# A change to a kernel

A Trainium2 kernel in Tile for eight cores. Each change is traced through the code before it is run; then its result is given, and at the end why.

## The inputs

From the reference program:

~~~python
kernel_name = 'mk_seq_preln_d2_jaxref_r8_5289cd'
~~~

The reference program's inputs, by name, type and shape, before any split over the cores:

~~~text
L0_attn_x: bfloat16 [8, 512, 256]
L0_attn_Wq: bfloat16 [256, 256]
L0_attn_bq: bfloat16 [256]
L0_attn_Wk: bfloat16 [256, 256]
L0_attn_bk: bfloat16 [256]
L0_attn_Wv: bfloat16 [256, 256]
L0_attn_bv: bfloat16 [256]
L0_attn_Wo: bfloat16 [256, 256]
L0_attn_bo: bfloat16 [256]
L0_ffn_Wr: bfloat16 [16, 256]
L0_ffn_bias: bfloat16 [16]
L0_ffn_Wg: bfloat16 [16, 256, 128]
L0_ffn_Wu: bfloat16 [16, 256, 128]
L0_ffn_Wd: bfloat16 [16, 128, 256]
L0_ffn_sWg: bfloat16 [256, 128]
L0_ffn_sWu: bfloat16 [256, 128]
L0_ffn_sWd: bfloat16 [128, 256]
L1_attn_W_attn: bfloat16 [256, 768]
L1_attn_b_attn: bfloat16 [768]
L1_attn_W_proj: bfloat16 [256, 256]
L1_attn_b_proj: bfloat16 [256]
L1_ffn_gate_weight: bfloat16 [32, 256]
L1_ffn_gate_up_proj: bfloat16 [32, 192, 256]
L1_ffn_down_proj: bfloat16 [32, 256, 96]
~~~

## The kernel

This version passes the check below.

~~~python
import numpy as np
import ml_dtypes
import concourse.bass as bass
import concourse.tile as tile
from concourse import mybir
BF = mybir.dt.bfloat16
HF = mybir.dt.float16
F32 = mybir.dt.float32
ALU = mybir.AluOpType
ACTF = mybir.ActivationFunctionType
AX = mybir.AxisListType
P = 128
D = 256
S = 512
H = 16
NCORES = 8
CH = 256
NCH = 2
HALL = [list(range(8))]
def input_shard_spec():
    c8 = ("core_a", "core_b", "hbm")
    return {
        "L0_attn_x": (c8, None, None),
        "L1_ffn_gate_up_proj": (c8, None, None),
        "L1_ffn_down_proj": (c8, None, None),
    }
NSUB = 14
ZMIN = 3e-4
FILL = 0.6
PM = 1.8
LATE = {"a01": 0.0, "m00": 0.05, "a10": 0.1, "m01": 0.1, "a11": 0.2, "m10": 0.3}
def _constants():
    hf = np.float16
    ident = np.eye(P, dtype=np.float32).astype(hf)
    sel = np.zeros((32, 4, P), np.float32)
    for m in range(4):
        for p in range(P):
            sel[(m * P + p) // 96, m, p] = 1.0
    identb = np.eye(P, dtype=np.float32).astype(ml_dtypes.bfloat16)
    tok = np.arange(S)
    posk = np.zeros((P, S), np.float32)
    poskd = np.zeros((P, S), np.float32)
    posq = np.zeros((4, P, S), np.float32)
    slopes = 2.0 ** (-0.5 * np.arange(1, H + 1))
    hi = slopes.astype(hf).astype(np.float64)
    lo = (slopes - hi).astype(hf).astype(np.float64)
    thr = [-(-(r + 1) * P // NSUB) for r in range(NSUB - 1)]
    loc = tok % P
    sub = sum((loc >= t).astype(np.int64) for t in thr)
    for j in range(4):
        b = 32 * j + 16
        posk[b + 0] = tok
        posk[b + 1] = tok
        posk[b + 2] = 1.0
        for r in range(NSUB - 1):
            poskd[b + 3 + r] = loc >= thr[r]
        for g in range(4):
            h = 4 * g + j
            posq[g, b + 0] = hi[h]
            posq[g, b + 1] = lo[h]
            posq[g, b + 2] = -slopes[h] * tok - (1.0 + 4.5 * slopes[h])
            for r in range(NSUB - 1):
                posq[g, b + 3 + r] = np.where(sub == r, -30000.0, 0.0)
    posq = np.ascontiguousarray(posq.transpose(1, 0, 2))
    posk2 = np.ascontiguousarray(np.stack([posk, poskd], axis=1))
    return ident, identb, posk2.astype(hf), posq.astype(hf), sel.astype(hf)
class K:
    pass
def kernel(tc, ins, outs):
    nc = tc.nc
    out = outs[0]
    x_in = ins["L0_attn_x"]
    ident_np, identb_np, posk_np, posq_np, sel_np = _constants()
    c_ident = nc.inline_tensor(ident_np, name="c_ident")
    c_identb = nc.inline_tensor(identb_np, name="c_identb")
    c_posk = nc.inline_tensor(posk_np, name="c_posk")
    c_sel = nc.inline_tensor(sel_np, name="c_sel")
    c_posq = nc.inline_tensor(posq_np, name="c_posq")
    scr = [[nc.dram_tensor(f"scr_{l}_{c}", [16 if l == 0 else 32, CH], HF) for c in range(NCH)] for l in range(2)]
    from contextlib import ExitStack, nullcontext
    with ExitStack() as es:
        cp = es.enter_context(tc.tile_pool(name="const", bufs=1))
        wk = es.enter_context(tc.tile_pool(name="work", bufs=3))
        bg = es.enter_context(tc.tile_pool(name="big", bufs=2))
        pt_pool = es.enter_context(tc.tile_pool(name="ptp", bufs=16))
        psp = es.enter_context(tc.psum_pool(name="ps", bufs=1))
        pvp = es.enter_context(tc.psum_pool(name="pvp", bufs=1))
        yp = es.enter_context(tc.psum_pool(name="yp", bufs=1))
        class PS:
            def tile(self, shape, dt, name, tag):
                return psp.tile(shape, dt, name=name, tag=tag, bufs=4 if tag == "mo" else 2)
        ps = PS()
        def const(shape, dt, name):
            return cp.tile(shape, dt, name=name, tag=name)
        xb = const([P, 4, D], BF, "xb")
        xv = x_in[0].rearrange("(t p) d -> p t d", p=P)
        nc.sync.dma_start(out=xb[:, 0:2, :], in_=xv[:, 0:2, :])
        def load_sq(name, ap, eng):
            t = const([P, 2, D], BF, name) if name not in ("wq0", "wk0") else wk.tile([P, 2, D], BF, name=name, tag="th")
            eng.dma_start(out=t[:], in_=ap.rearrange("(p k) n -> p k n", k=2))
            return t
        def row(name, ap, n, eng):
            t = const([1, n], BF, name)
            eng.dma_start(out=t[:], in_=ap.unsqueeze(0))
            return t
        def row_bc(name, ap, n, eng):
            t = const([P, n], BF, name)
            eng.dma_start(out=t[:], in_=ap.partition_broadcast(P))
            return t
        wk0 = load_sq("wk0", ins["L0_attn_Wk"][:, :], nc.scalar)
        wq0 = load_sq("wq0", ins["L0_attn_Wq"][:, :], nc.sync)
        ident = const([P, P], HF, "ident")
        nc.scalar.dma_start(out=ident[:], in_=c_ident[:, :])
        bq0 = row("bq0", ins["L0_attn_bq"][:], D, nc.sync)
        posk = const([P, 2, S], HF, "posk")
        posq = const([P, 4, S], HF, "posq")
        nc.sync.dma_start(out=posk[:], in_=c_posk[:, :, :])
        nc.sync.dma_start(out=posq[:, :, 0:CH], in_=c_posq[:, :, 0:CH])
        wv0 = load_sq("wv0", ins["L0_attn_Wv"][:, :], nc.sync)
        bv0 = row_bc("bv0", ins["L0_attn_bv"][:], D, nc.sync)
        nc.sync.dma_start(out=xb[:, 2:4, :], in_=xv[:, 2:4, :])
        nc.sync.dma_start(out=posq[:, :, CH:S], in_=c_posq[:, :, CH:S])
        gu = ins["L1_ffn_gate_up_proj"]
        prep = bg.tile([P, 4608], BF, name="prep", tag="big")
        gnat = prep[:, 0:1536].rearrange("p (a c h) -> p a c h", a=2, c=3)
        segs = []
        for i3 in range(3):
            f0 = i3 * P
            while f0 < (i3 + 1) * P:
                e = f0 // 96
                n = min((e + 1) * 96, (i3 + 1) * P) - f0
                segs.append((i3, f0 - i3 * P, e, f0 - e * 96, n))
                f0 += n
        identb = const([P, P], BF, "identb")
        nc.sync.dma_start(out=identb[:], in_=c_identb[:, :])
        for (i3, p0, e, i0, n) in segs:
            nc.sync.dma_start(out=gnat[p0:p0 + n, :, i3, :], in_=gu[e].rearrange("(two i) h -> i two h", two=2)[i0:i0 + n])
        dnat = prep[:, 1536:2304].rearrange("p (e k i) -> p e k i", e=4, k=2)
        nc.sync.dma_start(out=dnat, in_=ins["L1_ffn_down_proj"].rearrange("e (p k) i -> p e k i", k=2))
        bo0 = row_bc("bo0", ins["L0_attn_bo"][:], D, nc.sync)
        wo0 = load_sq("wo0", ins["L0_attn_Wo"][:, :], nc.sync)
        wr0n = const([16, D], BF, "wr0n")
        nc.sync.dma_start(out=wr0n[:], in_=ins["L0_ffn_Wr"][:, :])
        sel = const([32, 4, P], HF, "sel")
        nc.sync.dma_start(out=sel[:], in_=c_sel[:, :, :])
        rb0 = row_bc("rb0", ins["L0_ffn_bias"][:], 16, nc.sync)
        swg = const([P, 2, P], BF, "swg")
        nc.sync.dma_start(out=swg[:], in_=ins["L0_ffn_sWg"].rearrange("(p k) i -> p k i", k=2))
        swu = const([P, 2, P], BF, "swu")
        nc.sync.dma_start(out=swu[:], in_=ins["L0_ffn_sWu"].rearrange("(p k) i -> p k i", k=2))
        swd = const([P, D], BF, "swd")
        nc.sync.dma_start(out=swd[:], in_=ins["L0_ffn_sWd"][:, :])
        wg0 = const([P, 16, 2, P], BF, "wg0")
        wu0 = const([P, 16, 2, P], BF, "wu0")
        wd0 = const([P, 16, D], BF, "wd0")
        for a in range(0, 16, 4):
            nc.sync.dma_start(out=wg0[:, a:a + 4], in_=ins["L0_ffn_Wg"][a:a + 4].rearrange("e (p k) i -> p e k i", k=2))
            nc.sync.dma_start(out=wu0[:, a:a + 4], in_=ins["L0_ffn_Wu"][a:a + 4].rearrange("e (p k) i -> p e k i", k=2))
            nc.sync.dma_start(out=wd0[:, a:a + 4, :], in_=ins["L0_ffn_Wd"][a:a + 4].rearrange("e p h -> p e h"))
        wat = const([P, 2, 3 * D], BF, "wat")
        nc.sync.dma_start(out=wat[:], in_=ins["L1_attn_W_attn"].rearrange("(p k) n -> p k n", k=2))
        bat = row("bat", ins["L1_attn_b_attn"][:], 3 * D, nc.sync)
        bv1 = row_bc("bv1", ins["L1_attn_b_attn"][2 * D:3 * D], D, nc.sync)
        wo1 = load_sq("wo1", ins["L1_attn_W_proj"][:, :], nc.sync)
        bo1 = row_bc("bo1", ins["L1_attn_b_proj"][:], D, nc.sync)
        wr1n = const([32, D], BF, "wr1n")
        nc.sync.dma_start(out=wr1n[:], in_=ins["L1_ffn_gate_weight"][:, :])
        onesp = const([P, 1], BF, "onesp")
        nc.vector.memset(onesp[:], 1.0)
        ones1 = const([1, 1], BF, "ones1")
        nc.vector.memset(ones1[:], 1.0)
        shift1 = const([P, 1], F32, "shift1")
        nc.vector.memset(shift1[:], -2.0)
        mhalf = const([P, 2], F32, "mhalf")
        nc.vector.memset(mhalf[:], -0.5)
        def pad_weight(name, src, scale):
            t = wk.tile([P, 2, H, 32], BF, name=name, tag=name[:3], bufs=1)
            yield "V", 0.5
            nc.vector.memset(t[:].rearrange("p k h r -> p (k h r)").bitcast(F32), 0.0)
            for k in range(2):
                yield "V", 0.3
                nc.vector.tensor_scalar(out=t[:, k, :, 0:16], in0=src[:, k, :].rearrange("p (h r) -> p h r", r=16), scalar1=scale, scalar2=None, op0=ALU.mult)
            return t
        def pad_bias(name, src, scale):
            r = wk.tile([1, H, 32], BF, name=name + "_r", tag="brow", bufs=1)
            nc.vector.memset(r[:].rearrange("p h r -> p (h r)").bitcast(F32), 0.0)
            nc.vector.tensor_scalar(out=r[:, :, 0:16], in0=src.rearrange("p (h r) -> p h r", r=16), scalar1=scale, scalar2=None, op0=ALU.mult)
            yield "V", 0.5
            yield "T", 0.5, (("mo", 1),)
            pt = ps.tile([P, 4], F32, name="pb", tag="mo")
            for g in range(4):
                nc.tensor.matmul(pt[:, g:g + 1], lhsT=r[:, 4 * g:4 * g + 4, :], rhs=ones1[:], start=True, stop=True)
            t = const([P, 4], F32, name)
            yield "V", 0.2, (), ("mo",)
            nc.vector.tensor_copy(out=t[:], in_=pt[:])
            return t
        def transpose_small(name, src, e):
            t = const([P, 2, e], BF, name)
            yield "T", 0.3, (("mo", 1),)
            pt = ps.tile([P, 2, e], BF, name="tsm", tag="mo")
            for k in range(2):
                nc.tensor.transpose(pt[:, k, :], src[:, k::2], identb[0:e, 0:e])
            yield "V", 0.2, (), ("mo",)
            nc.vector.tensor_copy(out=t[:], in_=pt[:])
            return t
        L = [K(), K()]
        for l in range(2):
            c = L[l]
            c.l = l
            c.E = 16 if l == 0 else 32
            c.kT = const([P, 4, S], HF, f"kT{l}")
            c.kTd = const([P, 4, S], HF, "kTd") if l == 0 else c.kT
            c.va = const([P, 4, H, 17], HF, f"va{l}")
        qz = [const([P, 4, 4, CH], HF, f"qz{c}") for c in range(NCH)]
        def zero_qz(c):
            for g in range(4):
                nc.gpsimd.memset(qz[c][:, g].rearrange("p j n -> p (j n)").bitcast(F32), 0.0)
        zero_qz(0)
        xt = [const([P, D], F32, f"x{t}") for t in range(4)]
        zt = const([P, P], HF, "zt")
        nc.vector.memset(zt[:].bitcast(F32), 0.0)
        pvt = pvp.tile([P, H * 17 + P], F32, name="pvt", tag="pv")
        pvv = pvt[:, 0:H * 17].rearrange("p (h r) -> p h r", r=17)
        fl = pvt[:, H * 17:]
        def warm_up(n, start=False):
            for q in range(n):
                nc.tensor.matmul(fl, lhsT=zt[:, 0:P], rhs=zt[:, 0:P], start=start and q == 0, stop=True, skip_group_check=True)
        warm_up(48, True)
        def prep_attn(l, wk0=wk0, wq0=wq0):
            c = L[l]
            if l == 0:
                c.wq = yield from pad_weight("wqp0", wq0, 0.25)
                c.wk = yield from pad_weight("wkp0", wk0, 1.0)
                c.bq = yield from pad_bias("bqp0", bq0[:], 0.25)
                c.wv, c.bv, c.wo, c.bo = wv0[:], bv0, wo0, bo0
            else:
                c.wq = yield from pad_weight("wqp1", wat[:, :, 0:D], 0.25)
                c.wk = yield from pad_weight("wkp1", wat[:, :, D:2 * D], 1.0)
                c.bq = yield from pad_bias("bqp1", bat[:, 0:D], 0.25)
                c.wv, c.bv, c.wo, c.bo = wat[:, :, 2 * D:3 * D], bv1, wo1, bo1
            yield "V", 0.2
            nc.vector.memset(c.va[:, :, :, 16:17], 1.0)
        w1mine = prep[:, 2304:4608].rearrange("p (m n) -> p m n", m=3)
        w1 = const([P, NCORES, 3, 768], BF, "w1")
        def prep_moe1():
            for m in range(3):
                yield "T", 0.5, (("mo", 1),)
                pt = ps.tile([P, 2, 2, P], BF, name="wtp", tag="mo")
                for a in range(2):
                    for k in range(2):
                        nc.tensor.transpose(pt[:, a, k, :], gnat[:, a, m, k::2], identb[:])
                yield "A", 0.6, (), ("mo",)
                nc.scalar.activation(out=w1mine[:, m, 0:512], in_=pt[:].rearrange("p a k n -> p (a k n)"), func=ACTF.Copy)
                pk = wk.tile([P, 2, P], BF, name="pk", tag="pk")
                for (i3, p0, e, i0, n) in segs:
                    if i3 == m:
                        yield "V", 0.2
                        nc.vector.tensor_copy(out=pk[:, :, p0:p0 + n], in_=dnat[:, e, :, i0:i0 + n])
                yield "T", 0.3, (("mo", 1),)
                pt = ps.tile([P, 2, P], BF, name="wtp2", tag="mo")
                for k in range(2):
                    nc.tensor.transpose(pt[:, k, :], pk[:, k, :], identb[:])
                yield "V", 0.4, (), ("mo",)
                nc.vector.tensor_copy(out=w1mine[:, m, 512:768].rearrange("p (n k) -> p k n", k=2), in_=pt[:])
            yield "G", 0.5
            with tc.collective(replica_groups=HALL, shared_outs=[w1[:]], sems=1) as cc:
                (recv,) = cc.sems
                cc.remote_dma_broadcast_einops(w1[:].rearrange("p r m n -> p r (m n)"), w1mine.rearrange("p m n -> p (m n)"), remote_sem=recv, repeat="R p f -> S p R f")
                cc.wait_inc(recv, 16, acquire=[w1[:]])
        def layernorm(tag, srcs, pst):
            st = wk.tile([P, 2, 6], F32, name="st" + tag, tag="st" + tag[0])
            mv = wk.tile([P, 2, 2], F32, name="mv" + tag, tag="mv" + tag[0])
            rs = wk.tile([P, 2], F32, name="rs" + tag, tag="rs" + tag[0])
            xn = wk.tile([P, 2, D], HF, name="xn" + tag, tag="xn" + tag[0], bufs=1)
            xnT = wk.tile([P, 2, CH], HF, name="xnT" + tag, tag="xnT" + tag[0], bufs=2 if tag[0] == "m" else 1)
            for i in range(2):
                yield "V", 0.35
                nc.vector.bn_stats(out=st[:, i, :], in_=srcs[i])
                yield "V", 0.12
                nc.vector.bn_aggr(out=mv[:, i, :], in_=st[:, i, :])
            yield "V", 0.1
            nc.vector.tensor_scalar(out=rs[:], in0=mv[:, :, 1], scalar1=1e-5, scalar2=None, op0=ALU.add)
            yield "G", 0.2
            nc.gpsimd.tensor_tensor(out=rs[:], in0=rs[:], in1=mhalf[:], op=ALU.pow)
            for i in range(2):
                yield "V", 0.25
                nc.vector.tensor_scalar(out=xn[:, i, :], in0=srcs[i], scalar1=mv[:, i, 0:1], scalar2=rs[:, i:i + 1], op0=ALU.subtract, op1=ALU.mult)
            yield "T", 0.4, ((pst, 1),)
            pt = ps.tile([P, 2, CH], HF, name="xnp" + tag, tag=pst)
            for i in range(2):
                for k in range(2):
                    nc.tensor.transpose(pt[:, k, i * P:(i + 1) * P], xn[:, i, k::2], ident[:])
            yield "A", 0.5, (), (pst,)
            nc.scalar.copy(out=xnT[:], in_=pt[:])
            return xnT
        recs = const([P, 8, H], F32, "recs")
        def norm(pv, slot, pst):
            ctx = wk.tile([P, H, 16], HF, name="ctx", tag="ctx")
            yield "V", 0.12
            nc.vector.reciprocal(out=recs[:, slot, :], in_=pv[:, :, 16])
            yield "V", 0.4, (), (pst,)
            nc.vector.tensor_tensor(out=ctx[:], in0=pv[:, :, 0:16], in1=recs[:, slot, :].unsqueeze(2).broadcast_to([P, H, 16]), op=ALU.mult)
            return ctx
        def proj(c, t0, i, ctx):
            cT = wk.tile([P, 2, P], HF, name="cT", tag="cT")
            yield "T", 0.25, (("mo", 1),)
            pt = ps.tile([P, 2, P], HF, name="cTp", tag="mo")
            cf = ctx[:].rearrange("p h r -> p (h r)")
            for k in range(2):
                nc.tensor.transpose(pt[:, k, :], cf[:, k::2], ident[:])
            yield "A", 0.35, (), ("mo",)
            nc.scalar.copy(out=cT[:], in_=pt[:])
            yield "T", 0.25, (("mo", 1),)
            po = ps.tile([P, D], F32, name="po", tag="mo")
            for k in range(2):
                nc.tensor.matmul(po[:], lhsT=cT[:, k, :], rhs=c.wo[:, k, :], start=(k == 0), stop=(k == 1))
            yield "V", 0.35, (), ("mo",)
            nc.vector.tensor_tensor(out=xt[t0 + i][:], in0=po[:], in1=xt[t0 + i][:], op=ALU.add)
        def drain(gen):
            while True:
                try:
                    next(gen)
                except StopIteration as e:
                    return e.value
        def attn_max(l, ch):
            c = L[l]
            t0 = 2 * ch
            for i in range(2):
                nk = (t0 + i + 1) * P
                pv = pvv
                for h in range(H):
                    g, j = h // 4, h % 4
                    sp = ps.tile([P, 512], F32, name="scm", tag="ps")
                    nc.tensor.matmul(sp[:, 0:nk], lhsT=qz[ch][:, g, j, i * P:(i + 1) * P], rhs=c.kT[:, g, 0:nk], start=True, stop=True)
                    sc = wk.tile([P, 512], F32, name="scs", tag="qT", bufs=1)
                    nm = wk.tile([P, 1], F32, name="nm", tag="nm")
                    nc.vector.tensor_copy(out=sc[:, 0:nk], in_=sp[:, 0:nk])
                    nc.gpsimd.affine_select(out=sc[:, nk - P:nk], in_=sc[:, nk - P:nk], pattern=[[-1, P]], compare_op=ALU.is_ge, fill=-3e38, base=0, channel_multiplier=1)
                    nc.vector.tensor_reduce(out=nm[:], in_=sc[:, 0:nk], axis=AX.X, op=ALU.max, negate=True)
                    pq = pt_pool.tile([P, 512], HF, name="pq", tag="pT0")
                    nc.scalar.activation(out=pq[:, 0:nk], in_=sc[:, 0:nk], func=ACTF.Exp, bias=nm[:])
                    tp = ps.tile([P, 4, P], HF, name="tp", tag="mo")
                    for kt in range(t0 + i + 1):
                        nc.tensor.transpose(tp[:, kt, :], pq[:, kt * P:(kt + 1) * P], ident[:])
                    pT = pt_pool.tile([P, 4, P], HF, name="pTm", tag="pT0")
                    nc.scalar.copy(out=pT[:, 0:t0 + i + 1, :], in_=tp[:, 0:t0 + i + 1, :])
                    for kt in range(t0 + i + 1):
                        nc.tensor.matmul(pv[:, h, :], lhsT=pT[:, kt, :], rhs=c.va[:, kt, h, :], start=(kt == 0), stop=(kt == t0 + i))
                drain(proj(c, t0, i, drain(norm(pv, 4 * l + t0 + i, "pv"))))
        def qkv(l, ch, pst):
            c = L[l]
            t0 = 2 * ch
            q0 = ch * CH
            srcs = [xb[:, t0 + i, :] if l == 0 else xt[t0 + i][:] for i in range(2)]
            nm = f"{l}{ch}"
            cx = K()
            def ln():
                cx.xnT = yield from layernorm("a" + nm, srcs, pst)
                cx.qT = wk.tile([P, 4, CH], HF, name="qT", tag="qT", bufs=1)
            def qk(g, which):
                w = (c.wk, c.wq)[which]
                yield "T", 0.26 if l else 0.4, ((pst, 1),)
                pt = ps.tile([P, CH], F32, name="qk", tag=pst)
                for k in range(2):
                    nc.tensor.matmul(pt[:], lhsT=w[:, k, 4 * g:4 * g + 4, :], rhs=cx.xnT[:, k, :], start=(k == 0), stop=(k == 1 and l == 1))
                if l == 0:
                    nc.tensor.matmul(pt[:], lhsT=ident[:], rhs=posk[:, 0, q0:q0 + CH] if which == 0 else posq[:, g, q0:q0 + CH], start=False, stop=True)
                if which == 0:
                    o = c.kT[:, g, q0:q0 + CH]
                    if g % 2 == 0:
                        yield "A", 0.36, (), (pst,)
                        nc.scalar.activation(out=o, in_=pt[:], func=ACTF.Copy)
                    else:
                        yield "V", 0.36, (), (pst,)
                        nc.vector.tensor_copy(out=o, in_=pt[:])
                    if l == 0:
                        yield ("G", 0.6) if g and ch == 0 else ("V", 0.22)
                        (nc.gpsimd if g and ch == 0 else nc.vector).tensor_tensor(out=c.kTd[:, g, q0:q0 + CH], in0=o, in1=posk[:, 1, q0:q0 + CH], op=ALU.add)
                elif g % 2 == 1:
                    yield "A", 0.36, (), (pst,)
                    nc.scalar.activation(out=cx.qT[:, g, :], in_=pt[:], func=ACTF.Identity, bias=c.bq[:, g:g + 1])
                else:
                    yield "V", 0.36, (), (pst,)
                    nc.vector.tensor_scalar(out=cx.qT[:, g, :], in0=pt[:], scalar1=c.bq[:, g:g + 1], scalar2=None, op0=ALU.add)
            def spread(gs):
                for j in range(4):
                    r = slice(32 * j, 32 * j + 32)
                    yield "V", 0.2 if gs.stop - gs.start == 1 else 0.27
                    nc.vector.tensor_copy(out=qz[ch][r, gs, j, :], in_=cx.qT[r, gs])
            def v(i):
                yield "T", 0.26, ((pst, 1),)
                pt = ps.tile([P, D], F32, name="vp", tag=pst)
                for k in range(2):
                    nc.tensor.matmul(pt[:], lhsT=cx.xnT[:, k, i * P:(i + 1) * P], rhs=c.wv[:, k, :], start=(k == 0), stop=(k == 1))
                yield "V", 0.4, (), (pst,)
                nc.vector.tensor_tensor(out=c.va[:, t0 + i, :, 0:16], in0=pt[:].rearrange("p (h r) -> p h r", r=16), in1=c.bv[:].rearrange("p (h r) -> p h r", r=16), op=ALU.add)
            def res():
                for i in range(2):
                    yield "G", 0.6
                    nc.gpsimd.tensor_tensor(out=xt[t0 + i][:], in0=srcs[i], in1=c.bo[:], op=ALU.add)
            n = "q" + nm
            th = [(n + "ln", (), 0, ln())]
            for g in range(4):
                for w in range(2):
                    th.append((f"{n}{'kq'[w]}{g}", (n + "ln",), 1 + 0.1 * g + 0.01 * w, qk(g, w)))
                if g < 2:
                    th.append((f"{n}z{g}", (f"{n}q{g}",), 1 + 0.1 * g, spread(slice(g, g + 1))))
                if g == 3:
                    th.append((n + "z3", (n + "q2", n + "q3"), 1.3, spread(slice(2, 4))))
            for i in range(2):
                th.append((f"{n}v{i}", (n + "ln",), 1.15, v(i)))
            th.append((n + "r", (n + "ln",), 1.5, res()))
            return th
        def attn(l, ch, pst):
            c = L[l]
            t0 = 2 * ch
            pts = {}
            nm = f"{l}{ch}"
            cx = K()
            cx.pv = cx.pv1 = None
            cx.n0 = 0
            def pv_head(pv, i, h):
                for kt in range(t0 + i + 1):
                    kp = kt // 2
                    col = (kt % 2) * CH + i * P if (kp < ch or kt % 2 == 0) else CH
                    nc.tensor.matmul(pv[:, h, :], lhsT=pts[(kp, h)][:, col:col + P], rhs=c.va[:, kt, h, :], start=(kt == 0), stop=(kt == t0 + i))
            def score(g, j, kp):
                h = 4 * g + j
                diag = kp == ch
                k0 = kp * CH
                n = CH + P if diag else 2 * CH
                pst_ = "mo" if pst == "ps" and l==1 and h < 8 and (h * (ch + 1) + kp) % 2 == 1 else pst
                yield "T", (0.25 if diag else 0.26), ((pst_, 1),)
                sp = ps.tile([P, 512], F32, name="sc", tag=pst_)
                for a in range(2):
                    m = P if (diag and a == 1) else CH
                    for (w0, w1_, kk) in (((0, P, c.kTd), (P, CH, c.kT)) if (diag and a == 0 and l == 0) else ((0, m, c.kTd if diag else c.kT),)):
                        nc.tensor.matmul(sp[:, a * CH + w0:a * CH + w1_], lhsT=kk[:, g, k0 + a * P:k0 + (a + 1) * P], rhs=qz[ch][:, g, j, CH - m + w0:CH - m + w1_], start=True, stop=True)
                yield "A", (0.46 if diag else 0.56), (), (pst_,)
                pT = pt_pool.tile([P, n], HF, name="pT", tag=f"pT{int(diag)}")
                nc.scalar.activation(out=pT[:, 0:n], in_=sp[:, 0:n], func=ACTF.Exp, bias=(0.0 if l == 0 else shift1[:]))
                if diag:
                    yield "G", 0.38
                    w = pT[:].rearrange("p (a b) -> p a b", b=P)[:, 0::2, :]
                    nc.gpsimd.affine_select(out=w, in_=w, pattern=[[0, 2], [1, P]], compare_op=ALU.is_ge, fill=0.0, base=0, channel_multiplier=-1)
                pts[(kp, h)] = pT
            def pv0(h):
                yield "T", 0.035 * (t0 + 1), (lambda: () if cx.pv is not None else (("pv", 1),))
                if cx.pv is None:
                    cx.pv = pvv
                pv_head(cx.pv, 0, h)
            def tail0():
                ctx = yield from norm(cx.pv, 4 * l + t0, "pv")
                yield from proj(c, t0, 0, ctx)
            def tail1():
                for q in range(0, H, 4):
                    yield "T", 0.12 * (t0 + 2), (((pst, 1),) if q == 0 else ())
                    if q == 0:
                        pv1 = ps.tile([P, H, 17], F32, name="pv1", tag=pst)
                    for h in range(q, q + 4):
                        pv_head(pv1, 1, h)
                cx.ctx1 = yield from norm(pv1, 4 * l + t0 + 1, pst)
            def end1():
                yield from proj(c, t0, 1, cx.ctx1)
            n = "a" + nm
            q = "q" + nm
            th = []
            for g in range(4):
                for j in range(4):
                    h = 4 * g + j
                    z = f"{q}z{max(g, 3) if g >= 2 else g}"
                    for kp in range(ch + 1):
                        th.append((f"{n}s{kp}_{h}", (z, f"{q}k{g}") if kp == ch else (z,), 2 + 0.01 * h + 0.001 * kp, score(g, j, kp)))
                    th.append((f"{n}p{h}", tuple(f"{n}s{kp}_{h}" for kp in range(ch + 1)) + (f"{q}v0",), 1.9 + 0.001 * h, pv0(h)))
            every = tuple(f"{n}p{h}" for h in range(H)) + (q + "r",)
            th.append((n + "t0", every, 0.5, tail0()))
            th.append((n + "u1", every + (f"{q}v1",), 0.6, tail1()))
            th.append((n + "t1", (n + "u1",), 0.6, end1()))
            th.append((n, (n + "t0", n + "t1"), 0, iter(())))
            return th
        def router0(ch, lg):
            e = wk.tile([P, 2, 16], F32, name="re0", tag="re0")
            m8 = wk.tile([P, 2, 8], F32, name="rm0", tag="rm0")
            nm = wk.tile([P, 2], F32, name="rn0", tag="rn0")
            z = wk.tile([P, 2], F32, name="rz0", tag="rz0")
            s = wk.tile([P, 2], F32, name="rs0", tag="rs0")
            em = wk.tile([P, 2, 16], F32, name="rem0", tag="rem0")
            ce = wk.tile([P, 2, 16], HF, name="rce0", tag="rce0")
            yield "V", 0.15, (), ("mo",)
            nc.vector.tensor_tensor(out=e[:], in0=lg[:], in1=rb0[:].unsqueeze(1).broadcast_to([P, 2, 16]), op=ALU.add)
            for i in range(2):
                yield "V", 0.11
                nc.vector.max(out=m8[:, i, :], in_=e[:, i, :])
            yield "V", 0.11
            nc.vector.tensor_scalar(out=nm[:], in0=m8[:, :, 0], scalar1=-1.0, scalar2=None, op0=ALU.mult)
            ex = wk.tile([P, 2, 16], F32, name="rex0", tag="rex0")
            for i in range(2):
                yield "A", 0.27
                nc.scalar.activation(out=ex[:, i, :], in_=e[:, i, :], func=ACTF.Exp, bias=nm[:, i:i + 1], accum_out=z[:, i:i + 1])
                yield "V", 0.11
                nc.vector.scalar_tensor_tensor(out=em[:, i, :], in0=e[:, i, :], scalar=m8[:, i, 1:2], in1=ex[:, i, :], op0=ALU.is_ge, op1=ALU.mult, accum_out=s[:, i:i + 1])
            yield "V", 0.11
            nc.vector.scalar_tensor_tensor(out=s[:], in0=z[:], scalar=1e-9, in1=s[:], op0=ALU.mult, op1=ALU.add)
            yield "V", 0.11
            nc.vector.reciprocal(out=s[:], in_=s[:])
            for i in range(2):
                yield "V", 0.11
                nc.vector.tensor_scalar(out=ce[:, i, :], in0=em[:, i, :], scalar1=s[:, i:i + 1], scalar2=0.5, op0=ALU.mult, op1=ALU.mult)
            return ce
        zer8 = const([P, 8], F32, "zer8")
        nc.vector.memset(zer8[:], 0.0)
        def router1(ch, lg):
            def w(shape, n, dt=F32):
                return wk.tile(shape, dt, name="q" + n, tag="q" + n, bufs=1)
            m = w([P, 2], "m")
            e = w([P, 2, 32], "e")
            z = w([P, 2], "z")
            p8 = w([P, 2, 8], "p8")
            s8 = w([P, 2], "s8")
            cu = w([P, 2, 8], "cu")
            a = w([P, 2, 8], "a")
            v = w([P, 2, 8], "v")
            th = w([P, 2], "th")
            em = w([P, 2, 32], "em")
            ce = w([P, 2, 32], "ce", HF)
            yield "V", 0.11
            nc.vector.tensor_reduce(out=m[:], in_=lg[:], axis=AX.X, op=ALU.max, negate=True)
            for i in range(2):
                yield "A", 0.27
                nc.scalar.activation(out=e[:, i, :], in_=lg[:, i, :], func=ACTF.Exp, bias=m[:, i:i + 1], accum_out=z[:, i:i + 1])
            yield "V", 0.11, (), ("mo",)
            nc.vector.reciprocal(out=z[:], in_=z[:])
            yield "V", 0.11
            nc.vector.tensor_tensor(out=e[:], in0=e[:], in1=z[:].unsqueeze(2).broadcast_to([P, 2, 32]), op=ALU.mult)
            for i in range(2):
                yield "V", 0.11
                nc.vector.max(out=p8[:, i, :], in_=e[:, i, :])
            for i in range(2):
                yield "V", 0.11
                nc.vector.tensor_tensor_scan(out=cu[:, i, :], data0=p8[:, i, :], data1=zer8[:], initial=0.0, op0=ALU.add, op1=ALU.add)
            yield "V", 0.11
            nc.vector.tensor_scalar(out=s8[:], in0=cu[:, :, 7], scalar1=1e-12, scalar2=None, op0=ALU.max)
            yield "V", 0.11
            nc.vector.reciprocal(out=s8[:], in_=s8[:])
            yield "V", 0.11
            nc.vector.tensor_tensor(out=cu[:], in0=cu[:], in1=s8[:].unsqueeze(2).broadcast_to([P, 2, 8]), op=ALU.mult)
            yield "V", 0.11
            nc.vector.tensor_scalar(out=a[:], in0=cu[:], scalar1=0.8, scalar2=4.0, op0=ALU.is_ge, op1=ALU.mult)
            yield "V", 0.11
            nc.vector.tensor_copy(out=v[:, :, 0], in_=p8[:, :, 0])
            yield "V", 0.11
            nc.vector.tensor_tensor(out=v[:, :, 1:8], in0=p8[:, :, 1:8], in1=a[:, :, 0:7], op=ALU.add)
            yield "V", 0.11
            nc.vector.tensor_reduce(out=th[:], in_=v[:], axis=AX.X, op=ALU.min)
            for i in range(2):
                yield "V", 0.11
                nc.vector.scalar_tensor_tensor(out=em[:, i, :], in0=e[:, i, :], scalar=th[:, i:i + 1], in1=e[:, i, :], op0=ALU.is_ge, op1=ALU.mult, accum_out=s8[:, i:i + 1])
            yield "V", 0.11
            nc.vector.tensor_scalar(out=s8[:], in0=s8[:], scalar1=1e-12, scalar2=None, op0=ALU.max)
            yield "V", 0.11
            nc.vector.reciprocal(out=s8[:], in_=s8[:])
            for i in range(2):
                yield "V", 0.11
                nc.vector.tensor_scalar(out=ce[:, i, :], in0=em[:, i, :], scalar1=s8[:, i:i + 1], scalar2=0.5, op0=ALU.mult, op1=ALU.mult)
            return ce
        bclast = [None]
        def moe(l, ch, final=None, prev=()):
            c = L[l]
            t0 = 2 * ch
            E = c.E
            nm = f"m{l}{ch}"
            cx = K()
            cx.y = None
            cx.nd = 0
            nu = 16 if l == 0 else 24
            npe = 16 if (l, ch) == (0, 0) else 4
            groups = ([[-1]] if l == 0 else []) + [[m, m + 1] for m in range(0, nu, 2)]
            def chain():
                cx.xnT = yield from layernorm(nm, [xt[t0 + i][:] for i in range(2)], "mo")
            def route():
                yield "T", 0.3, (("mo", 1),)
                lg = ps.tile([P, 2, E], F32, name="lg", tag="mo")
                for i in range(2):
                    for k in range(2):
                        nc.tensor.matmul(lg[:, i, :], lhsT=cx.xnT[:, k, i * P:(i + 1) * P], rhs=c.wrT[:, k, :], start=(k == 0), stop=(k == 1))
                ce = yield from (router0 if l == 0 else router1)(ch, lg)
                cx.cT = cT = wk.tile([E, 2, P], HF, name="ceT", tag="ceT")
                yield "T", 0.25, (("mo", 1),)
                pt = ps.tile([E, 2, P], HF, name="ceTp", tag="mo")
                for i in range(2):
                    nc.tensor.transpose(pt[:, i, :], ce[:, i, :], ident[:])
                yield "V", 0.3, (), ("mo",)
                nc.vector.tensor_copy(out=cT[:], in_=pt[:])
                s = scr[l][ch]
                if npe < nu:
                    nc.sync.dma_start(out=s[:, :], in_=cT[:].rearrange("e a p -> e (a p)"))
                cx.bc = bc = bg.tile([P, nu, CH], HF, name="bc", tag="big")
                if l == 0:
                    for a in range(npe, 16, 4):
                        nc.sync.dma_start(out=bc[:, a:a + 4, :], in_=s[a:a + 4, :].partition_broadcast(P))
                else:
                    sv = s.rearrange("(g a) n -> a g n", a=4)
                    for qi, (i3, p0, e, i0, n) in enumerate(segs):
                        g0 = -(-(npe - i3) // 3)
                        bclast[0] = nc.sync.dma_start(out=bc[p0:p0 + n].rearrange("p (g c) h -> p g c h", c=3)[:, g0:, i3, :], in_=sv[e, g0:].partition_broadcast(n))
            def spread(m):
                yield "T", 0.26, (("mo", 1),)
                pt = ps.tile([P, 2, CH], F32, name="bcp", tag="mo")
                for mi in range(2):
                    nc.tensor.matmul(pt[:, mi, :], lhsT=(ident[0:16, m + mi:m + mi + 1].broadcast_to([16, P]) if l == 0 else sel[0:32, m + mi, :]), rhs=cx.cT[:].rearrange("e a p -> e (a p)"), start=True, stop=True)
                if npe > 4:
                    yield "V", 0.6, (), ("mo",)
                    nc.vector.tensor_copy(out=cx.bc[:, m:m + 2, :], in_=pt[:])
                else:
                    yield "A", 0.55, (), ("mo",)
                    nc.scalar.copy(out=cx.bc[:, m:m + 2, :], in_=pt[:])
            def dma_wait():
                yield "D", 6.0 if l == 0 else 8.0
            def group(gi, ms):
                n = len(ms)
                gt = "ps" if gi % 3 == 2 and (l == 1 and (ch or gi > 4) or (l, ch) == (0, 0) and gi > 4) else "mo"
                yield "T", 0.52, ((gt, 2),)
                gp = ps.tile([P, n, CH], F32, name="gp", tag=gt)
                up = ps.tile([P, n, CH], F32, name="up", tag=gt)
                wds = []
                for mi, m in enumerate(ms):
                    if mi:
                        yield "T", 0.52
                    if m < 0:
                        wg, wu, wd = swg[:], swu[:], swd[:]
                    elif l == 0:
                        wg, wu, wd = wg0[:, m], wu0[:, m], wd0[:, m]
                    else:
                        wm = w1[:, m // 3, m % 3]
                        wg = wm[:, 0:256].rearrange("p (k n) -> p k n", k=2)
                        wu = wm[:, 256:512].rearrange("p (k n) -> p k n", k=2)
                        wd = wm[:, 512:768]
                    wds.append(wd)
                    for pt, w in ((gp, wg), (up, wu)):
                        for k in range(2):
                            nc.tensor.matmul(pt[:, mi, :], lhsT=w[:, k, :], rhs=cx.xnT[:, k, :], start=(k == 0), stop=(k == 1))
                silu = (l, ch) == (1, 1)
                early = gi == 0 and prev
                yield "A", 0.15 + 0.2 * n, (("th", 1),)
                th = wk.tile([P, n, CH], HF, name="th", tag="th")
                nc.scalar.activation(out=th[:], in_=gp[:], func=ACTF.Silu if silu else ACTF.Tanh, scale=1.0 if silu else 0.5)
                yield "V", 0.1 + 0.27 * n, (("c1", 1),), ((gt,) if not silu else (gt, gt)), True
                c1 = wk.tile([P, n, CH], HF, name="c1", tag="c1", bufs=2)
                if ms[0] < 0:
                    nc.vector.tensor_scalar(out=c1[:], in0=up[:], scalar1=0.5, scalar2=None, op0=ALU.mult)
                elif silu:
                    nc.vector.scalar_tensor_tensor(out=c1[:], in0=up[:], scalar=2.0, in1=cx.bc[:, ms[0]:ms[0] + n, :], op0=ALU.mult, op1=ALU.mult)
                else:
                    nc.vector.tensor_tensor(out=c1[:], in0=up[:], in1=cx.bc[:, ms[0]:ms[0] + n, :], op=ALU.mult)
                if silu:
                    a1 = th
                else:
                    yield "V", 0.1 + 0.27 * n, (("a1", 1),), ("th", gt)
                    a1 = wk.tile([P, n, CH], HF, name="a1", tag="a1", bufs=3)
                    nc.vector.scalar_tensor_tensor(out=a1[:], in0=th[:], scalar=1.0, in1=gp[:], op0=ALU.add, op1=ALU.mult)
                ht = "hx" if early else "hh"
                hh = wk.tile([P, n, CH], HF, name="hh", tag=ht, bufs=1 if early else 3)
                dve = silu or gi % 3 == 1 or gi == len(groups) - 1
                yield "V" if dve else "G", 0.36 if dve else 1.1, ((ht, 1),), ("th" if silu else "a1", "c1")
                (nc.vector if dve else nc.gpsimd).tensor_tensor(out=hh[:], in0=a1[:], in1=c1[:], op=ALU.mult)
                yield "T", 0.24 * n, (lambda: () if cx.y else (("y", 1),)), (ht,)
                if cx.y is None:
                    cx.y = yp.tile([P, 2, D], F32, name="y", tag="y")
                for mi in range(n):
                    for i in range(2):
                        nc.tensor.matmul(cx.y[:, i, :], lhsT=hh[:, mi, i * P:(i + 1) * P], rhs=wds[mi], start=(cx.nd == 0 and mi == 0 and i == 0), stop=(cx.nd == len(groups) - 1 and mi == n - 1), skip_group_check=True)
                cx.nd += 1
            def finish():
                for i in range(2):
                    yield "V", 0.4, (), (("y",) if i else ())
                    nc.vector.tensor_tensor(out=(xt[t0 + i][:] if final is None else final[:, i, :]), in0=cx.y[:, i, :], in1=xt[t0 + i][:], op=ALU.add)
            th = [(nm + "ln", (), 0, chain()), (nm + "rt", (nm + "ln",), 0, route())]
            for m in range(0, npe, 2):
                th.append((f"{nm}b{m}", (nm + "rt",), 0.1 if m < 4 else 3.9 + 0.001 * m / 2, spread(m)))
            th.append((nm + "d", (nm + "rt",), 0.1, dma_wait()))
            for gi, ms in enumerate(groups):
                w = nm + "ln" if ms[0] < 0 else f"{nm}b{ms[0]}" if ms[0] < npe else nm + "d"
                th.append((f"{nm}g{gi}", (w,) + (prev if gi else ()), (1.8 if (l, ch) == (0, 1) else 4) + 0.001 * gi, group(gi, ms)))
            th.append((nm, tuple(f"{nm}g{gi}" for gi in range(len(groups))), 0.2, finish()))
            return th
        ov = out[:, :, :].rearrange("r (t p) d -> p r t d", p=P)
        fin = [const([P, 2, D], BF, f"fin{c}") for c in range(NCH)]
        xall = nc.dram_tensor("xall", [NCORES, P, 4 * D], BF)
        def share_x():
            with tc.collective(replica_groups=HALL, shared_outs=[xall[:, :, :]], sems=1) as cc:
                inc = cc.remote_dma_broadcast_einops(xall[:, :, :], xb[:].rearrange("p t d -> p (t d)"), remote_sem=cc.sems[0], repeat="R p f -> S R p f")
                cc.wait_inc(cc.sems[0], inc, acquire=[xall[:, :, :]])
        flag = const([1, 1], mybir.dt.int32, "flag")
        def share_flag():
            ok = wk.tile([P, 8 * H], F32, name="ok", tag="th")
            cnt = wk.tile([P, 1], F32, name="cnt", tag="cnt", bufs=1)
            cnh = wk.tile([P, 1], BF, name="cnh", tag="cnh", bufs=1)
            mine = wk.tile([1, 16], F32, name="mine", tag="fmine", bufs=1)
            every = wk.tile([1, NCORES, 16], F32, name="every", tag="fevery", bufs=1)
            bad = wk.tile([1, 1], F32, name="bad", tag="fbad", bufs=1)
            rf = recs[:].rearrange("p a h -> p (a h)")
            yield "V", 0.15
            nc.vector.tensor_scalar(out=ok[:], in0=rf, scalar1=1.0 / ZMIN, scalar2=None, op0=ALU.is_le)
            yield "V", 0.2
            nc.vector.scalar_tensor_tensor(out=ok[:], in0=rf, scalar=0.0, in1=ok[:], op0=ALU.is_gt, op1=ALU.mult, accum_out=cnt[:])
            yield "V", 0.1
            nc.vector.tensor_copy(out=cnh[:], in_=cnt[:])
            yield "T", 0.1, (("ps", 1),)
            pt = ps.tile([1, 1], F32, name="fl", tag="ps")
            nc.tensor.matmul(pt[:], lhsT=cnh[:], rhs=onesp[:], start=True, stop=True)
            yield "V", 0.2, (), ("ps",)
            nc.vector.memset(mine[:], 0.0)
            nc.vector.tensor_copy(out=mine[:, 0:1], in_=pt[:])
            yield "G", 0.5
            with tc.collective(replica_groups=HALL, shared_outs=[every[:]], sems=1) as cc:
                cc.remote_dma_broadcast_einops(every[:], mine[:], remote_sem=cc.sems[0], repeat="R p f -> S p R f")
                cc.wait_inc(cc.sems[0], 16, acquire=[every[:]])
            flagged.append((bad, every))
        flagged = []
        def read_flag():
            bad, every = flagged[0]
            nc.vector.tensor_reduce(out=bad[:], in_=every[:, :, 0], axis=AX.X, op=ALU.min)
            nc.vector.tensor_scalar(out=flag[:], in0=bad[:], scalar1=P * 8 * H - 0.5, scalar2=None, op0=ALU.is_lt)
        def recompute_all():
            for a in range(0, 16, 4):
                nc.sync.dma_start(out=wg0[:, a:a + 4], in_=ins["L0_ffn_Wg"][a:a + 4].rearrange("e (p k) i -> p e k i", k=2))
                nc.sync.dma_start(out=wu0[:, a:a + 4], in_=ins["L0_ffn_Wu"][a:a + 4].rearrange("e (p k) i -> p e k i", k=2))
            with tc.For_i(0, NCORES, 1) as b:
                nc.sync.dma_start(out=xb[:].rearrange("p t d -> p (t d)"), in_=xall[bass.ds(b, 1), :, :].rearrange("o p f -> (o p) f"))
                for l in range(2):
                    if l == 0:
                        drain(prep_attn(0, load_sq("wk0", ins["L0_attn_Wk"][:, :], nc.sync), load_sq("wq0", ins["L0_attn_Wq"][:, :], nc.sync)))
                    else:
                        drain(prep_attn(1))
                    for ch in range(NCH):
                        for th in qkv(l, ch, "ps"):
                            drain(th[3])
                        attn_max(l, ch)
                    for ch in range(NCH):
                        for th in moe(l, ch, fin[ch] if l == 1 else None):
                            drain(th[3])
                for ch in range(NCH):
                    nc.sync.dma_start(out=out[bass.ds(b, 1), ch * CH:(ch + 1) * CH, :].rearrange("o (t p) d -> p (o t) d", p=P), in_=fin[ch][:])
        def send(ch):
            evt = (wg0 if ch == 0 else wu0)[:].rearrange("p e k i -> p (e k i)").rearrange("p (t r d) -> p t r d", t=2, r=NCORES)
            with tc.collective(replica_groups=HALL, shared_outs=[evt[:, 0], evt[:, 1]], sems=2) as cc:
                for i in range(2):
                    cc.remote_dma_broadcast_einops(evt[:, i], fin[ch][:, i], remote_sem=cc.sems[i], repeat="R p f -> S p R f")
                for i in range(2):
                    cc.wait_inc(cc.sems[i], 16, acquire=[evt[:, i]])
                    if ch == 0:
                        d = nc.sync.dma_start(out=ov[:, :, i, :], in_=evt[:, i])
                    else:
                        d = (nc.sync if i == 0 else nc.scalar).dma_start(out=ov[:, :, 2 + i, :], in_=evt[:, i])
                    tc.declare_no_dep(d.ins, group="outw", reason="disjoint rows of the output")
                    tc.add_to_no_dep_group("outw", d.ins)
        drain(prep_attn(0))
        for th in qkv(0, 0, "mo"):
            drain(th[3])
        L[0].wrT = drain(transpose_small("wrT0", wr0n, 16))
        def prep1():
            yield from prep_attn(1)
            L[1].wrT = yield from transpose_small("wrT1", wr1n, 32)
        def call(fn, eng="G", dur=0.3):
            yield eng, dur
            fn()
        def later(dt):
            yield "D", dt
        def zero1():
            for g in range(4):
                yield "V", 0.6
                nc.vector.memset(qz[1][:, g].rearrange("p j n -> p (j n)").bitcast(F32), 0.0)
        class Thread:
            def __init__(self, name, deps, prio, gen):
                self.name, self.deps, self.prio, self.gen = name, deps, prio, gen
                self.t, self.seg, self.eng, self.held = None, None, None, {}
        depth = {"mo": 4, "ps": 2, "y": 1, "pv": 1, "th": 3, "a1": 3, "c1": 2, "hh": 3, "hx": 1}
        rel = {k: [] for k in depth}
        free = {}
        done = {"start": 0.0}
        done.update({f"q00{x}": 0.0 for x in ("ln", "k0", "k1", "k2", "k3", "q0", "q1", "q2", "q3", "z0", "z1", "z3", "v0", "v1", "r")})
        def announce(th):
            try:
                th.seg = next(th.gen)
                return True
            except StopIteration:
                done[th.name] = th.t
                return False
        def slot_time(th):
            acq = th.seg[2] if len(th.seg) > 2 else ()
            if callable(acq):
                acq = acq()
            t = 0.0
            for tag, n in acq:
                r = rel[tag]
                for q in range(n):
                    k = len(r) + q - depth[tag]
                    if k >= 0:
                        if r[k] is None:
                            return None, acq
                        t = max(t, r[k])
            return t, acq
        def run(specs):
            todo = [Thread(*sp) for sp in specs]
            live = []
            while todo or live:
                more = True
                while more:
                    more = False
                    for th in list(todo):
                        if all(d in done for d in th.deps):
                            todo.remove(th)
                            th.t = max([done[d] for d in th.deps] + [0.0])
                            if announce(th):
                                live.append(th)
                            else:
                                more = True
                best = None
                for th in live:
                    ts, acq = slot_time(th)
                    if ts is None:
                        continue
                    e = th.seg[0]
                    r, w = th.was if len(th.seg) > 4 else (th.t, th.eng)
                    lat = 0.0 if w == e else (0.3 if w == "T" else 0.2 if e != "T" else 0.3)
                    t = max(r + lat, ts + 0.1, free.get(e, 0.0) if e != "D" else 0.0)
                    key = (t + (0.0 if th.prio < 1 else LATE.get(th.name[:3], 0.1)), th.prio)
                    if best is None or key < best[0]:
                        best = (key, t, th, acq)
                _, t, th, acq = best
                e, d = th.seg[0], th.seg[1]
                for tag, n in acq:
                    for _ in range(n):
                        th.held.setdefault(tag, []).append(len(rel[tag]))
                        rel[tag].append(None)
                back = th.seg[3] if len(th.seg) > 3 else ()
                th.was = (th.t, th.eng)
                th.t = max(th.t, t + d) if len(th.seg) > 4 else t + d
                th.eng = e
                if e == "T" and t - free.get("T", t) > 0.25:
                    warm_up(int((t - free["T"] - 0.1) * FILL / 0.07))
                if e != "D":
                    free[e] = t + d
                for tag in back:
                    rel[tag][th.held[tag].pop(-1 if len(th.seg) > 4 else 0) if tag not in ("y", "pv") else -1] = t + d
                if not announce(th):
                    live.remove(th)
        def after(ev, specs):
            return [(n, tuple(d) + (ev if isinstance(ev, tuple) else (ev,)), p, g) for n, d, p, g in specs]
        specs = attn(0, 0, "mo")
        specs += [("zero1", (), 0.9, zero1())] + after("zero1", [(n, d, p + 2.2, g) for n, d, p, g in qkv(0, 1, "mo")])
        specs += [("pm", ("q01z3",), PM, prep_moe1()), ("sx", ("pm",), 1.8, call(share_x))]
        specs += after(("a00u1", "q01r"), attn(0, 1, "ps")) + [("p1", ("a00",), 2.5, prep1())]
        specs += after("a00", moe(0, 0))
        specs += after(("m00", "q01r", "p1"), qkv(1, 0, "ps")) + after(("m00", "a01u1"), attn(1, 0, "ps"))
        specs += after("a01", moe(0, 1, None, ("m00",)))
        specs += after(("m01", "q10r"), qkv(1, 1, "ps")) + after(("m01", "a10u1"), attn(1, 1, "ps"))
        specs += after("a10", moe(1, 0, fin[0], ("m01",)))
        specs += after("a11", moe(1, 1, fin[1], ("m10",)))
        specs += [("sf", ("a11",), 5, share_flag()), ("m10l", ("m10", "m11rt"), 5, later(6.0)), ("s0", ("m10l",), 5, call(lambda: send(0)))]
        ET = mybir.EngineType
        with tc.manual_schedule(engines={ET.PE, ET.Activation, ET.DVE}):
            run(specs)
        send(1)
        read_flag()
        again = nc.values_load(flag[0:1, 0:1], min_val=0, max_val=1, skip_runtime_bounds_check_because="only compared with zero")
        with tc.If(again != 0):
            recompute_all()
~~~

## The check

Each version is built for the chip and then run in the instruction-level simulator with its race detector on. The run must end, and the outputs must be finite and agree with the reference within bounds. A version can fail by a data race, a semaphore race, a deadlock, NaN or inf, wrong values, a read of memory that it has not written, or a refusal by the build. The simulator fills memory that was never written with NaN and refuses most reads of bytes that still belong to an earlier tile. Tile gives a tile its slot at its first write; tiles of one tag take their slots in the order in which the code first writes them, while other ready work may be reordered; a deadlock over slots is found when the kernel is built.

## Change 1, to the kernel above

~~~diff
--- before.py
+++ after.py
@@ -27,8 +27,7 @@
 NSUB = 14
 ZMIN = 3e-4
 FILL = 0.6
-PM = 1.8
-LATE = {"a01": 0.0, "m00": 0.05, "a10": 0.1, "m01": 0.1, "a11": 0.2, "m10": 0.3}
+LATE = {"a01": 0.0, "m00": 0.1, "a10": 0.1, "m01": 0.1, "a11": 0.15, "m10": 0.3}
 def _constants():
     hf = np.float16
     ident = np.eye(P, dtype=np.float32).astype(hf)
@@ -849,7 +848,7 @@
             return [(n, tuple(d) + (ev if isinstance(ev, tuple) else (ev,)), p, g) for n, d, p, g in specs]
         specs = attn(0, 0, "mo")
         specs += [("zero1", (), 0.9, zero1())] + after("zero1", [(n, d, p + 2.2, g) for n, d, p, g in qkv(0, 1, "mo")])
-        specs += [("pm", ("q01z3",), PM, prep_moe1()), ("sx", ("pm",), 1.8, call(share_x))]
+        specs += [("pm", ("zero1",), 1.95, prep_moe1()), ("sx", ("pm",), 1.8, call(share_x))]
         specs += after(("a00u1", "q01r"), attn(0, 1, "ps")) + [("p1", ("a00",), 2.5, prep1())]
         specs += after("a00", moe(0, 0))
         specs += after(("m00", "q01r", "p1"), qkv(1, 0, "ps")) + after(("m00", "a01u1"), attn(1, 0, "ps"))
~~~

### Trace

1. The diff in order.
   - `PM = 1.8` is deleted. Its one other use was the "pm" spec.
   - `LATE`: "m00" goes 0.05 to 0.1 and "a11" 0.2 to 0.15. This only moves the keys in `run`, and so the emission order on PE, Activation and DVE.
   - "pm" now depends on "zero1" instead of "q01z3", with priority 1.95. It touches tags "mo", "pk" and "big" (`prep`), the tile `w1`, and one collective. No shape, bank or index changes.

2. Is a name left undefined? `PM` is no longer used in `specs`, and `recompute_all` never calls `prep_moe1`. "zero1" is a thread name that enters `done` when its generator ends, after four V segments of 0.6, so about 2.4 on the model clock. "sx" still follows "pm". Closed.

3. Does pm read something not yet written? It reads `gnat`, `dnat` and `identb`. All three have their `nc.sync.dma_start` in the code before `run`, so the dependencies are recorded and an earlier pm merely stalls for the load. `pk` is filled by the `segs` of each m: columns 0-95 and 96-127 for m=0, 0-63 and 64-127 for m=1, 0-31 and 32-127 for m=2. Each covers 128.

4. Does `w1` still precede its readers? `group` for l=1 reads `w1[:, m // 3, m % 3]`, with m10 behind a10 and so behind m00. pm starts earlier than before, with default lateness 0.1 and priority 1.95 ahead of the a00 scores (2.0 and up), so its collective is emitted well before. Closed by that order.

5. Slots of "big" (bufs=2): `prep`, then bc of m00, m01, m10, m11. m00 takes the second slot. m01 needs `prep` released, whose last reader is pm's broadcast, now earlier. m10 needs m00's bc, and a10 waits for m00. m11 needs m01's, and a11 waits for m01. No cycle.

6. Can the model run out of choices, `best` being None? pm takes one "mo" at a time: T acquires, then A or V releases through `("mo",)`, three times two. It holds nothing while acquiring. The three `pk` tiles fit bufs=3. Scores and `qk` behave alike. Closed.

7. Unmodelled tags with one slot are the harder place. `pad_weight` uses `tag=name[:3], bufs=1`, so `wqp1` in p1 takes the slot of `wqp0`, which q01's `qk` matmuls read. p1 depends only on "a00", at priority 2.5 against q01's 3.2 and up. Could p1's memset now be emitted ahead of the last q01 matmul? pm adds about T 2.4, A 1.8 and V 2.4, mostly beside the 16 score evacuations (7.4 on A), and its last round can fall beside a00's tail, where q01 catches up. That narrows the margin.

8. Against it: pm's A and mo use delays the scores and hence a00 itself, while q01's layernorm runs on V meanwhile. A small inversion is also not a cycle by itself: the DVE memset would wait for a PE matmul, and it closes only if PE, before that matmul, needs a DVE instruction behind the memset. The exact interleaving cannot be settled by hand, so this stays a possible deadlock.

9. `qT` and the "a" `xnT`, one slot each: q10 waits for m00, "q01r" and p1. A whole MoE lies between. Raising m00 to 0.1 makes its groups (priority 4) lose ties to q01 (3.2), which helps q01 finish first. Closed.

10. `pT1` has 16 slots, and a01 waits for a00u1, whose dependencies include all 16 `pv0` threads; a10 and a11 wait likewise. `xnT` "m" has 2: m11 lies behind a11, which follows m01. "hx": m11's first group comes after m01, so m10's holder can advance. The 0.15 for a11 does not alter these dependencies.

11. PSUM: `warm_up` counts shift with the gaps, yet add products of `zt` zeros with `start=False` into `fl`. By the Trainium skill's PSUM page such a matmul clears no written-bits, so head sums in that bank stand.

12. Collectives: all cores share one program, and sx still follows pm. The semaphores and the 16 waited for are unchanged.

13. Forecast: the values do not depend on the order, and the moved reads are tracked. The riskiest new ordering is pm beside q01 before p1's `wqp1`; it is eased by a00 being delayed as well. A pass is likelier, with a deadlock as the alternative.

Verdict before the run: it passes the check (chance of passing: 72 in 100).

### Result

The version deadlocked.

~~~text
concourse.bass_interp.DeadlockException: Deadlock detected!
Tile wqp1_675 (needed by I-727, InstMemset from kernel.py::178) is waiting for a slot of tag 'wqp' of pool 'work' (bufs=1); all of that tag's slots are held by wqp0_269.
If the tiles on a line above must be live at the same time, raise bufs= for their tag or give some of them another tag.
Core 0, ins I-736, InstTensorScalarPtr from kernel.py::181 deadlocked waiting for instruction I-727, InstMemset from kernel.py::178 to complete in instruction I-736
Core 0, ins I-739, InstTensorScalarPtr from kernel.py::181 deadlocked waiting for instruction I-727, InstMemset from kernel.py::178 to complete in instruction I-739
Core 0, ins I-739, InstTensorScalarPtr from kernel.py::181 deadlocked waiting for instruction I-736, InstTensorScalarPtr from kernel.py::181 to start in instruction I-739
Core 0, ins I-746, InstTensorScalarPtr from kernel.py::286 deadlocked waiting for instruction I-739, InstTensorScalarPtr from kernel.py::181 to start in instruction I-746
Core 0, ins I-747, InstTensorScalarPtr from kernel.py::286 deadlocked waiting for instruction I-746, InstTensorScalarPtr from kernel.py::286 to start in instruction I-747
Core 0, ins I-755, InstMemset from kernel.py::178 deadlocked waiting for instruction I-747, InstTensorScalarPtr from kernel.py::286 to start in instruction I-755
Core 0, ins I-759, InstTensorScalarPtr from kernel.py::181 deadlocked waiting for instruction I-758, InstTensorScalarPtr from kernel.py::181 to start in instruction I-759
Core 0, ins I-761, InstMemset from kernel.py
~~~

## Trying a fix

Step 7 found it. `wqp1_675`, needed by the memset I-727 at line 178, waits for the one slot of `wqp`, held by `wqp0_269`, because `p1` waits only for `a00`. The repair makes `p1` wait for the `q01` projections; waiting also for the spreads and `v` threads orders `q10`'s one-slot `qT` and `xnT`.

~~~diff
--- before.py
+++ after.py
@@ -850,5 +850,5 @@
         specs += [("zero1", (), 0.9, zero1())] + after("zero1", [(n, d, p + 2.2, g) for n, d, p, g in qkv(0, 1, "mo")])
         specs += [("pm", ("zero1",), 1.95, prep_moe1()), ("sx", ("pm",), 1.8, call(share_x))]
-        specs += after(("a00u1", "q01r"), attn(0, 1, "ps")) + [("p1", ("a00",), 2.5, prep1())]
+        specs += after(("a00u1", "q01r"), attn(0, 1, "ps")) + [("p1", ("a00",) + tuple(f"q01{x}" for x in ("k0", "k1", "k2", "k3", "z0", "z1", "z3", "v0", "v1")), 2.5, prep1())]
         specs += after("a00", moe(0, 0))
         specs += after(("m00", "q01r", "p1"), qkv(1, 0, "ps")) + after(("m00", "a01u1"), attn(1, 0, "ps"))
~~~

Every matmul on `wqp0` and `wkp0` is now emitted before the memsets of `wqp1` and `wkp1`, since each spread follows its `q` threads. No `q01` thread depends on `p1`, so the thread graph gains no cycle, and no space is added. The risk is a second inversion in the shifted order, such as `q11` against `q10` on `qT` or `xnT`, which `m01` separates only by time. A pass is clearly likelier. Chance of passing: 87 in 100.

The patched version passed the check.

The pass confirms that the added waits of `p1` remove the deadlock; the patched version was not run on a chip. The patch cures the fault and keeps change 1 whole, but gives up any overlap of `prep1` with the `q01` projections. `v0` and `v1`, and the spreads as guards of `qT`, go beyond the fault reported and were not tested alone. `q11` after `q10` is one like place still open.

## Why change 1 failed

Deciding rule, from the code and the message: when a one-slot tile's new writer is emitted ahead of a reader of the old tile, a cycle closes if the reader's engine, before that reader, needs an instruction behind the writer, and `depth` has no entry for "wqp" or "wkp". The original kernel had the same bare `("a00",)`; there the emission order alone, probably through pm waiting for "q01z3", left no such cycle.

On a chip. The build stops while the instructions are being ordered, so no program exists and nothing reaches a chip.

The trace in hindsight. Step 7 found the tag, the missing dependency and the narrowed margin; step 8 kept it as a possible deadlock, and step 13 then forecast a pass. Step 8's "pm's A and mo use delays the scores and hence a00 itself" is fair as far as it goes, since 1.95 wins ties against the scores at 2.0 and up. That a00 would be held back enough to keep p1 behind q01 was assumed, not run through `slot_time` and the keys, and step 13 repeated it. The code shows that q01 can be held back too: pm formerly waited for "q01z3", and so for the query projections q2 and q3, which have the lowest priority of the four; now it begins at "zero1" with 1.95, ahead of q01's projections in ties, and takes "mo" slots from them.

Step 8's condition for a cycle was right, but it did not weigh how easily it is met: every q01 `qk` needs a "mo" slot that DVE or Activation work frees.

Step 6 checked "mo" and `pk`, so its finding covers nothing about "wqp". Step 9's "lose ties to q01" concerns m00, which comes after a00 and cannot order p1 behind q01. Step 9 also closed `qT` and the "a" `xnT` on timing: m00, "q01r" and the old p1 depend on none of q01's projections or spreads, so "A whole MoE lies between" is a margin and not an order. In the patched version q10 follows q01's projections, spreads and `v` threads through p1. Between q10 and q11 there is still only such a margin. Steps 4 and 5 likewise rest on how early pm is emitted: no thread of m01 or m10 depends on pm, so no dependency puts its broadcast ahead of m01's `bc` or m10's reads of `w1`.

To carry over. When a thread's dependency or priority moves in a manual schedule, list the tags that the scheduler's own slot model omits, the one-slot tags first, and check that the writer of a tile that reuses a slot depends, directly or through other threads, on every reader of the tile that held it. If only timing separates them, the margin is not an argument for a pass.
